# Cross-attention stage: the Pool engine's per-tile schedule of low-half query, weight and layer-norm work

A Trainium2 kernel in raw Bass, reviewed for correctness before it was run.

## The reference

~~~python
import numpy as np
import jax
import jax.numpy as jnp
def _softmax(x, axis=-1):
    return jax.nn.softmax(x, axis=axis)
def _gelu(x):
    return jax.nn.gelu(x, approximate=True)
def _silu(x):
    return jax.nn.silu(x)
def _sigmoid(x):
    return jax.nn.sigmoid(x)
def _layernorm(x, axis=-1, eps=1e-05):
    m = jnp.mean(x, axis=axis, keepdims=True)
    v = jnp.var(x, axis=axis, keepdims=True)
    return (x - m) / jnp.sqrt(v + eps)
def _scatter_add(tgt, idx, src, axis=0):
    return tgt.at[idx].add(src)
def _segment_sum(src, seg, n):
    return jax.ops.segment_sum(src, seg, n)
kernel_name = 'mk_decoder_postln_d1_seqx_r8_f8f59e'
def setup_inputs(seed: int=0):
    np.random.seed(seed)
    _w = jnp.asarray
    def _rec_inputs():
        import jax
        import jax.numpy as jnp
        _rk = jax.random.key(seed)
        x = 0.0002279 + 0.9999 * jax.random.normal(jax.random.fold_in(_rk, 1), (16, 100, 128), jnp.float32)
        _lenS = 100 - jax.random.randint(jax.random.fold_in(_rk, 7), (16,), 0, max(1, 100 // 4) + 1, jnp.int32)
        _lenS2 = 1444 - jax.random.randint(jax.random.fold_in(_rk, 8), (16,), 0, max(1, 1444 // 4) + 1, jnp.int32)
        _ctx_1024P = jax.random.normal(jax.random.fold_in(_rk, 11), (16, 16, 128), jnp.float32)
        _ctx_1024c = jax.random.dirichlet(jax.random.fold_in(_rk, 511), 0.3 * jnp.ones((16,), jnp.float32), (16, 1444))
        _ctx_1024t = jnp.einsum('bsk,bkd->bsd', _ctx_1024c, _ctx_1024P)
        _ctx_1024t = _ctx_1024t * jax.lax.rsqrt(jnp.mean(jnp.square(_ctx_1024t)) + 1e-12) * 0.953939
        ctx_1024 = -0.000392918 + 0.999932 * (_ctx_1024t + 0.3 * jax.random.normal(jax.random.fold_in(_rk, 611), (16, 1444, 128), jnp.float32))
        fside_Bx16_0 = 0.119436 + 0.907674 * jax.random.normal(jax.random.fold_in(_rk, 12), (16, 16), jnp.float32)
        return (x, ctx_1024, fside_Bx16_0)
    x, ctx_1024, fside_Bx16_0 = _rec_inputs()
    def _L0_attn_setup():
        import jax, jax.numpy as jnp
        import numpy as np
        EPS = 1e-06
        LN3 = 1.0986122886681098
        ROPE_BASE = 10000.0
        def exact_rmsnorm(x, g):
            ms = jnp.mean(jnp.square(x), axis=-1, keepdims=True)
            return x * jax.lax.rsqrt(ms + EPS) * g
        def ternary_rope(t):
            S, D = (t.shape[-2], t.shape[-1])
            half = D // 2
            inv_freq = 1.0 / ROPE_BASE ** (jnp.arange(half, dtype=jnp.float32) / half)
            ang = jnp.arange(S, dtype=jnp.float32)[:, None] * inv_freq[None, :]
            cos = jnp.round(jnp.cos(ang))
            sin = jnp.round(jnp.sin(ang))
            cos = jnp.concatenate([cos, cos], axis=-1)
            sin = jnp.concatenate([sin, sin], axis=-1)
            rot = jnp.concatenate([-t[..., half:], t[..., :half]], axis=-1)
            return t * cos + rot * sin
        def ternary_softmax(x, axis=-1):
            return jax.nn.softmax(x * LN3, axis=axis)
        key = jax.random.key(seed)
        ks = jax.random.split(key, 6)
        B, S, D = (4, 512, 128)
        x = jax.random.normal(ks[0], (B, S, D), dtype=jnp.float32)
        g_norm = jnp.ones((D,), dtype=jnp.float32)
        w_qkv = jax.random.normal(ks[1], (D, 3 * D), dtype=jnp.float32) * 0.02
        b_qkv = jnp.zeros((3 * D,), dtype=jnp.float32)
        w_proj = jax.random.normal(ks[2], (D, D), dtype=jnp.float32) * 0.02
        b_proj = jnp.zeros((D,), dtype=jnp.float32)
        return {'x': x, 'g_norm': g_norm, 'w_qkv': w_qkv, 'b_qkv': b_qkv, 'w_proj': w_proj, 'b_proj': b_proj}
    _L0_attn_all = _L0_attn_setup()
    _L0_attn_in = {k: v for k, v in _L0_attn_all.items() if k in ('g_norm', 'w_qkv', 'b_qkv', 'w_proj', 'b_proj')}
    del _L0_attn_all
    def _L0_xattn_setup():
        import jax, jax.numpy as jnp
        import numpy as np
        DIM = 128
        HEADS = 16
        DIM_HEAD = 64
        INNER = HEADS * DIM_HEAD
        EPS = 1e-05
        def layernorm(x, w, b):
            mu = jnp.mean(x, axis=-1, keepdims=True)
            var = jnp.mean(jnp.square(x - mu), axis=-1, keepdims=True)
            return (x - mu) * jax.lax.rsqrt(var + EPS) * w + b
        key = jax.random.key(seed)
        ks = jax.random.split(key, 9)
        b, n1, n2 = (4, 512, 32)
        x = jax.random.normal(ks[0], (b, n1, DIM), dtype=jnp.float32)
        latents = jax.random.normal(ks[1], (b, n2, DIM), dtype=jnp.float32)
        shift = jax.random.normal(ks[2], (b, HEADS), dtype=jnp.float32)
        scale = jax.random.normal(ks[3], (b, HEADS), dtype=jnp.float32)
        s = 1.0 / np.sqrt(DIM)
        Wq = jax.random.normal(ks[4], (DIM, INNER), dtype=jnp.float32) * s
        Wkv = jax.random.normal(ks[5], (DIM, 2 * INNER), dtype=jnp.float32) * s
        Wout = jax.random.normal(ks[6], (INNER, DIM), dtype=jnp.float32) * (1.0 / np.sqrt(INNER))
        ln1_w = jnp.ones((DIM,), jnp.float32)
        ln1_b = jnp.zeros((DIM,), jnp.float32)
        ln2_w = jnp.ones((DIM,), jnp.float32)
        ln2_b = jnp.zeros((DIM,), jnp.float32)
        return {'x': x, 'latents': latents, 'shift': shift, 'scale': scale, 'ln1_w': ln1_w, 'ln1_b': ln1_b, 'ln2_w': ln2_w, 'ln2_b': ln2_b, 'Wq': Wq, 'Wkv': Wkv, 'Wout': Wout}
    _L0_xattn_all = _L0_xattn_setup()
    _L0_xattn_in = {k: v for k, v in _L0_xattn_all.items() if k in ('ln1_w', 'ln1_b', 'ln2_w', 'ln2_b', 'Wq', 'Wkv', 'Wout')}
    del _L0_xattn_all
    def _L0_ffn_setup():
        import jax, jax.numpy as jnp
        import numpy as np
        H = 8
        KD = 128
        TOPK = 8
        NUM_KEYS = 32
        N_EXPERTS = NUM_KEYS * NUM_KEYS
        N_DIM = 128
        BN_EPS = 1e-05
        def gelu_new(x):
            c = jnp.sqrt(jnp.asarray(2.0 / jnp.pi, x.dtype))
            return 0.5 * x * (1.0 + jnp.tanh(c * (x + 0.044715 * x * x * x)))
        key = jax.random.key(seed)
        ks = jax.random.split(key, 5)
        b, s = (2, 128)
        x = jax.random.normal(ks[0], (b, s, N_DIM), dtype=jnp.float32)
        w_q = jax.random.normal(ks[1], (N_DIM, 2 * H * KD), dtype=jnp.float32) * 0.02
        bn_gamma = jnp.ones((2 * H * KD,), dtype=jnp.float32)
        bn_beta = jnp.zeros((2 * H * KD,), dtype=jnp.float32)
        keys = jax.random.normal(ks[2], (H, NUM_KEYS, 2, KD), dtype=jnp.float32) * 0.02
        down_embed = jax.random.normal(ks[3], (N_EXPERTS, N_DIM), dtype=jnp.float32) * 0.02
        up_embed = jax.random.normal(ks[4], (N_EXPERTS, N_DIM), dtype=jnp.float32) * 0.02
        return {'x': x, 'w_q': w_q, 'bn_gamma': bn_gamma, 'bn_beta': bn_beta, 'keys': keys, 'down_embed': down_embed, 'up_embed': up_embed}
    _L0_ffn_all = _L0_ffn_setup()
    _L0_ffn_in = {k: v for k, v in _L0_ffn_all.items() if k in ('w_q', 'bn_gamma', 'bn_beta', 'keys', 'down_embed', 'up_embed')}
    del _L0_ffn_all
    return {'x': x, 'ctx_1024': ctx_1024, 'fside_Bx16_0': fside_Bx16_0, 'L0_attn_g_norm': _L0_attn_in['g_norm'], 'L0_attn_w_qkv': _L0_attn_in['w_qkv'], 'L0_attn_b_qkv': _L0_attn_in['b_qkv'], 'L0_attn_w_proj': _L0_attn_in['w_proj'], 'L0_attn_b_proj': _L0_attn_in['b_proj'], 'L0_xattn_ln1_w': _L0_xattn_in['ln1_w'], 'L0_xattn_ln1_b': _L0_xattn_in['ln1_b'], 'L0_xattn_ln2_w': _L0_xattn_in['ln2_w'], 'L0_xattn_ln2_b': _L0_xattn_in['ln2_b'], 'L0_xattn_Wq': _L0_xattn_in['Wq'], 'L0_xattn_Wkv': _L0_xattn_in['Wkv'], 'L0_xattn_Wout': _L0_xattn_in['Wout'], 'L0_ffn_w_q': _L0_ffn_in['w_q'], 'L0_ffn_bn_gamma': _L0_ffn_in['bn_gamma'], 'L0_ffn_bn_beta': _L0_ffn_in['bn_beta'], 'L0_ffn_keys': _L0_ffn_in['keys'], 'L0_ffn_down_embed': _L0_ffn_in['down_embed'], 'L0_ffn_up_embed': _L0_ffn_in['up_embed']}
def reference(x, ctx_1024, fside_Bx16_0, L0_attn_g_norm, L0_attn_w_qkv, L0_attn_b_qkv, L0_attn_w_proj, L0_attn_b_proj, L0_xattn_ln1_w, L0_xattn_ln1_b, L0_xattn_ln2_w, L0_xattn_ln2_b, L0_xattn_Wq, L0_xattn_Wkv, L0_xattn_Wout, L0_ffn_w_q, L0_ffn_bn_gamma, L0_ffn_bn_beta, L0_ffn_keys, L0_ffn_down_embed, L0_ffn_up_embed):
    import jax
    import jax.numpy as jnp
    def _L0_attn_ref(x, g_norm, w_qkv, b_qkv, w_proj, b_proj):
        import jax, jax.numpy as jnp
        import numpy as np
        EPS = 1e-06
        LN3 = 1.0986122886681098
        ROPE_BASE = 10000.0
        def exact_rmsnorm(x, g):
            ms = jnp.mean(jnp.square(x), axis=-1, keepdims=True)
            return x * jax.lax.rsqrt(ms + EPS) * g
        def ternary_rope(t):
            S, D = (t.shape[-2], t.shape[-1])
            half = D // 2
            inv_freq = 1.0 / ROPE_BASE ** (jnp.arange(half, dtype=jnp.float32) / half)
            ang = jnp.arange(S, dtype=jnp.float32)[:, None] * inv_freq[None, :]
            cos = jnp.round(jnp.cos(ang))
            sin = jnp.round(jnp.sin(ang))
            cos = jnp.concatenate([cos, cos], axis=-1)
            sin = jnp.concatenate([sin, sin], axis=-1)
            rot = jnp.concatenate([-t[..., half:], t[..., :half]], axis=-1)
            return t * cos + rot * sin
        def ternary_softmax(x, axis=-1):
            return jax.nn.softmax(x * LN3, axis=axis)
        D = x.shape[-1]
        scale = 1.0 / jnp.sqrt(jnp.float32(D))
        residual = x
        h = exact_rmsnorm(x, g_norm)
        qkv = h @ w_qkv + b_qkv
        q, k, v = jnp.split(qkv, 3, axis=-1)
        q = ternary_rope(q)
        k = ternary_rope(k)
        scores = jnp.einsum('bsd,btd->bst', q, k) * scale
        attn = ternary_softmax(scores, axis=-1)
        o = jnp.einsum('bst,btd->bsd', attn, v)
        return o @ w_proj + b_proj + residual
    def _L0_xattn_ref(x, latents, shift, scale, ln1_w, ln1_b, ln2_w, ln2_b, Wq, Wkv, Wout):
        import jax, jax.numpy as jnp
        import numpy as np
        DIM = 128
        HEADS = 16
        DIM_HEAD = 64
        INNER = HEADS * DIM_HEAD
        EPS = 1e-05
        def layernorm(x, w, b):
            mu = jnp.mean(x, axis=-1, keepdims=True)
            var = jnp.mean(jnp.square(x - mu), axis=-1, keepdims=True)
            return (x - mu) * jax.lax.rsqrt(var + EPS) * w + b
        b = x.shape[0]
        xn = layernorm(x, ln1_w, ln1_b)
        ln = layernorm(latents, ln2_w, ln2_b)
        q = ln @ Wq
        kv = xn @ Wkv
        k, v = jnp.split(kv, 2, axis=-1)
        q = q.reshape(b, -1, HEADS, DIM_HEAD)
        k = k.reshape(b, -1, HEADS, DIM_HEAD)
        v = v.reshape(b, -1, HEADS, DIM_HEAD)
        q = q * (1.0 + scale[:, None, :, None]) + shift[:, None, :, None]
        attn_scale = DIM_HEAD ** (-0.5)
        qk = jnp.einsum('bihd,bjhd->bhij', q.astype(jnp.float32), k.astype(jnp.float32)) * attn_scale
        attn = jax.nn.softmax(qk, axis=-1).astype(v.dtype)
        out = jnp.einsum('bhij,bjhd->bihd', attn, v)
        out = out.reshape(b, -1, INNER)
        return out @ Wout
    def _L0_ffn_ref(x, w_q, bn_gamma, bn_beta, keys, down_embed, up_embed):
        import jax, jax.numpy as jnp
        import numpy as np
        H = 8
        KD = 128
        TOPK = 8
        NUM_KEYS = 32
        N_EXPERTS = NUM_KEYS * NUM_KEYS
        N_DIM = 128
        BN_EPS = 1e-05
        def gelu_new(x):
            c = jnp.sqrt(jnp.asarray(2.0 / jnp.pi, x.dtype))
            return 0.5 * x * (1.0 + jnp.tanh(c * (x + 0.044715 * x * x * x)))
        b, n, d = x.shape
        q = jnp.einsum('bnd,de->bne', x, w_q)
        mean = jnp.mean(q, axis=(0, 1))
        var = jnp.var(q, axis=(0, 1))
        q = (q - mean) * jax.lax.rsqrt(var + BN_EPS) * bn_gamma + bn_beta
        q = q.reshape(b, n, 2, H, KD).transpose(2, 0, 1, 3, 4)
        sim = jnp.einsum('pbnhd,hkpd->pbnhk', q, keys)
        sx, ix = jax.lax.top_k(sim[0], TOPK)
        sy, iy = jax.lax.top_k(sim[1], TOPK)
        all_scores = (sx[..., :, None] + sy[..., None, :]).reshape(b, n, H, TOPK * TOPK)
        all_indices = (ix[..., :, None] * NUM_KEYS + iy[..., None, :]).reshape(b, n, H, TOPK * TOPK)
        scores, pk = jax.lax.top_k(all_scores, TOPK)
        indices = jnp.take_along_axis(all_indices, pk, axis=-1)
        wd = down_embed[indices]
        wu = up_embed[indices]
        h = jnp.einsum('bnd,bnhkd->bnhk', x, wd)
        h = gelu_new(h)
        h = jax.nn.softmax(scores, axis=-1) * h
        out = jnp.einsum('bnhk,bnhkd->bnd', h, wu)
        return out
    x = _layernorm(x + _L0_attn_ref(x, L0_attn_g_norm, L0_attn_w_qkv, L0_attn_b_qkv, L0_attn_w_proj, L0_attn_b_proj), axis=-1)
    x = _layernorm(x + _L0_xattn_ref(ctx_1024, x, fside_Bx16_0, fside_Bx16_0, L0_xattn_ln1_w, L0_xattn_ln1_b, L0_xattn_ln2_w, L0_xattn_ln2_b, L0_xattn_Wq, L0_xattn_Wkv, L0_xattn_Wout), axis=-1)
    x = _layernorm(x + _L0_ffn_ref(x, L0_ffn_w_q, L0_ffn_bn_gamma, L0_ffn_bn_beta, L0_ffn_keys, L0_ffn_down_embed, L0_ffn_up_embed), axis=-1)
    return x
_drawn_inputs = setup_inputs
def setup_inputs(seed=0):
    import zlib
    import numpy as np
    out = dict(_drawn_inputs(seed))
    spreads = {'L0_attn_g_norm': (1.0, 0.6),
     'L0_attn_b_qkv': (0.0, 0.767),
     'L0_attn_b_proj': (0.0, 0.1),
     'L0_xattn_ln1_w': (1.0, 0.2),
     'L0_xattn_ln1_b': (0.0, 0.1),
     'L0_xattn_ln2_w': (1.0, 0.2),
     'L0_xattn_ln2_b': (0.0, 0.314),
     'L0_ffn_bn_gamma': (1.0, 0.6),
     'L0_ffn_bn_beta': (0.0, 0.8)}
    factors = {'L0_attn_w_qkv': 8.0,
     'L0_attn_w_proj': 4.821,
     'L0_ffn_w_q': 8.0,
     'L0_ffn_keys': 8.0,
     'L0_ffn_down_embed': 8.0,
     'L0_ffn_up_embed': 8.0}
    for name, (base, spread) in spreads.items():
        noise = np.random.default_rng([zlib.crc32(name.encode()), seed]).standard_normal(out[name].shape)
        drawn = base * np.exp(spread * noise) if base else spread * noise
        out[name] = jnp.asarray(drawn.astype(out[name].dtype))
    for name, factor in factors.items():
        out[name] = (out[name] * factor).astype(out[name].dtype)
    return out
~~~

## The kernel before

This version failed with a data race:

~~~text
RaceCondition: Single-core race (core 0)
WRITE(q_lo0) without proper synchronization with prior op WRITE(q_lo0) which is Pool instruction #48, but this WRITE is only synchronized with Pool instructions through #44.
Prior Instruction I-1507 :  PL TensorTensor wait:S[q_hi_done]>=1 out=[dt.float16@q_lo0_set:[[1600, 128], [1, 400]]] in=[dt.float32@q32_set:[[1600, 128], [1, 400]], dt.float16@q_hi0_set:[[1600, 128], [1, 400]]] op=AluOpType.subtract  update:S[q_lo_done]++1
Current Instruction I-1518 :  PL TensorTensor wait:S[q_hi_done]>=1 out=[dt.float16@q_lo0_set:[[1600, 128], [1, 400]]] in=[dt.float32@q32_set:[[1600, 128], [1, 400]], dt.float16@q_hi0_set:[[1600, 128], [1, 400]]] op=AluOpType.subtract  update:S[q_lo_done]++1
~~~

Parts that the change does not touch are left out, as marked.

~~~python
from contextlib import ExitStack
import concourse.bass as bass
from concourse import mybir
F32 = mybir.dt.float32
F16 = mybir.dt.float16
BF16 = mybir.dt.bfloat16
U32 = mybir.dt.uint32
ALU = mybir.AluOpType
ACT = mybir.ActivationFunctionType
AX_X = mybir.AxisListType.X
P = 128
B, S, D = 16, 100, 128
NT = B * S
G = 4
NG = B // G
T = 1444
TF = T // P
TR = T - TF * P
NTILE = TF + 1
H, DH = 16, 64
HQ = H * S
PW = NTILE * P
NM = (HQ + P - 1) // P
LN3 = 1.0986122886681098
ATT_SCALE = LN3 / float(D) ** 0.5
EPS_RMS, EPS = 1e-6, 1e-5
QA_SCALE = 64.0
HEADROOM = 6.0
FH, KEYS, KD, NE = 8, 32, 128, 1024
NB = 2 * FH
def front(nc, a, m, ps):
    with ExitStack() as ctx:
        def sb(name, shape, dt=F32):
            return ctx.enter_context(nc.sbuf_tensor(name, shape, dt))
        def sem(name):
            return ctx.enter_context(nc.semaphore(name))
# ... lines 37 to 155 left out
        LD_ATT, LD_FOLD = 16 * 19, 16 * 6
# ... lines 157 to 420 left out
class Batch:
    def __init__(self, i, off):
        self.i, self.off = i, off
    def val(self, coef, const):
        v = coef * self.off + const
        return v if self.i is None else self.i * (2 * coef) + v
    def next(self, n=1):
        return Batch(self.i, self.off + n)
# ... lines 429 to 459 left out
def context_stats(dve, c, bt, part):
    if part == 0:
        dve.wait_ge(c.ctx_ld[bt.par], bt.val(16, 32 - 16 * bt.par))
        if bt.off >= 2:
            dve.wait_ge(c.xh_done, bt.val(1, -1))
            dve.wait_ge(c.ctx_rstd, bt.val(1, 0))
    if part < 3:
        for n in range(4 * part, 4 * part + 4):
            r = rows_of(n)
            ins = dve.bn_stats(c.cst[0:r, n, :], c.raw[bt.par][0:r, n, :])
        if part == 2:
            ins.then_inc(c.ctx_stat, 1)
    else:
        dve.wait_ge(c.ctx_stat, bt.val(3, 1))
        dve.sem_inc(c.dve_waited, 1)
        for n in range(NTILE):
            r = rows_of(n)
            ins = dve.bn_aggr(c.cmv[bt.par][0:r, n, :], c.cst[0:r, n, :])
        ins.then_inc(c.ctx_stat, 1)
        dve.wait_ge(c.ctx_stat, bt.val(3, 2))
        if bt.off >= 1:
            dve.wait_ge(c.ctx_rstd, bt.val(1, 0))
        dve.tensor_scalar(c.cve[:, :], c.cmv[bt.par][:, :, 1], EPS, None, ALU.add).then_inc(c.ctx_stat, 1)
def context_rstd(pool, c, nhalf, bt):
    pool.wait_ge(c.ctx_stat, bt.val(3, 3))
    if bt.off >= 2:
        pool.wait_ge(c.xh_done, bt.val(1, -1))
    pool.tensor_tensor(out=c.crs[bt.par][:, :], in0=c.cve[:, :], in1=nhalf[:, 0:NTILE], op=ALU.pow).then_inc(c.ctx_rstd, 1)
def context_norm(dve, c, bt, part):
    if part == 0:
        dve.wait_ge(c.ctx_rstd, bt.val(1, 1))
        if bt.off >= 1:
            dve.wait_ge(c.xa_lo_done, bt.val(1, 0))
    for n in range(4 * part, 4 * part + 4):
        r = rows_of(n)
        ins = dve.tensor_scalar(c.xh[0:r, n, 1:D], c.raw[bt.par][0:r, n, 1:D], c.cmv[bt.par][0:r, n, 0:1],
                                c.crs[bt.par][0:r, n:n + 1], ALU.subtract, ALU.mult)
    if part == 2:
        ins.then_inc(c.xh_done, 1)
def context_hi(act, c, bt):
    act.wait_ge(c.xh_done, bt.val(1, 1))
    if bt.off >= 2:
        act.wait_ge(c.pv_done, NM * (bt.off - 1))
    act.activation(c.xa_hi[bt.par][:, :, :], c.xh[:, :, :], ACT.Copy).then_inc(c.xa_hi_done, 1)
def context_lo(pool, c, bt):
    pool.wait_ge(c.xa_hi_done, bt.val(1, 1))
    if bt.off >= 2:
        pool.wait_ge(c.pv_done, NM * (bt.off - 1))
    pool.tensor_tensor(out=c.xa_lo[bt.par][:, :, :], in0=c.xh[:, :, :], in1=c.xa_hi[bt.par][:, :, :],
                       op=ALU.subtract).then_inc(c.xa_lo_done, 1)
def rows_of(n):
    return P if n < TF else TR
LAG = 5
RING = 6
E_BUF, P_BUF, N_BUF = 2, 3, 4
LAST = HQ - (NM - 1) * P
GROUPS = (NM + 1) // 2
ALL_TILES = B * NM
POOL_LO = (1, 4, 7, 10)
Q_SLOTS = (0, 2, 4, 7)
Y_SLOTS = (10, 12, NM + 1, NM + 3, NM + 5, NM + 6)
Y_HEADS = tuple(tuple(range(h, min(h + 3, H))) for h in range(0, H, 3))
DRAIN = LAG + 3
def tile_cols(i):
    return slice(i * P, min((i + 1) * P, HQ))
def tile_rows(i):
    return slice(0, P) if i < NM - 1 else slice(P - LAST, P)
def tile_first_query(i):
    return min(i * P, HQ - P)
def lo_of(t):
    b, i = divmod(t, NM)
    pool = b * len(POOL_LO) + sum(k <= i for k in POOL_LO)
    return pool if i in POOL_LO else t + 1 - pool
def jobs_of(t):
    if t < 0:
        return [("q", 0, g) for g in range(4)] if t == -1 else []
    b, i = divmod(t, NM)
    out = []
    for g, s in enumerate(Y_SLOTS):
        if i == s % NM and 0 <= b - s // NM < B:
            out.append(("Y", b - s // NM, g))
    for g, s in enumerate(Q_SLOTS):
        if i == s and b + 1 < B:
            out.append(("q", b + 1, g))
    return out
JOBS = [j for t in range(-1, ALL_TILES + DRAIN) for j in jobs_of(t)]
def job_number(job):
    return JOBS.index(job)
def taken_of(k):
    return sum(j[0] == JOBS[k][0] for j in JOBS[:k + 1])
def group_end(t):
    return t % NM % 2 == 1 or t % NM == NM - 1
def group_number(t):
    return t // NM * GROUPS + t % NM // 2
def cross(nc, a, m, ps):
    with ExitStack() as ctx:
        def sb(name, shape, dt=F32):
            return ctx.enter_context(nc.sbuf_tensor(name, shape, dt))
        def sem(name):
            return ctx.enter_context(nc.semaphore(name))
        nhalf = m["nhalf"]
        w2h, sc1, kb, x1, x2 = m["w2h"], m["sc1"], m["kb"], m["x1"], m["x2"]
        qa_hi, qa_lo, ln_hi, ln_lo = m["qa_hi"], m["qa_lo"], m["ln_hi"], m["ln_lo"]
        xT_hi = [sb(f"xT_hi{i}", [D, PW], F16) for i in range(2)]
        xT_lo = [sb(f"xT_lo{i}", [D, PW], F16) for i in range(2)]
        sc_cur, kb_cur = sb("sc_cur", [D, H]), sb("kb_cur", [D, H])
        q32 = sb("q32", [D, HQ])
        q_hi = [sb(f"q_hi{i}", [D, HQ], F16) for i in range(2)]
        q_lo = [sb(f"q_lo{i}", [D, HQ], F16) for i in range(2)]
        nmax, bias = sb("nmax", [P, N_BUF]), sb("bias", [P, N_BUF])
        e32 = [sb(f"e32_{i}", [P, T]) for i in range(E_BUF)]
        p = [sb(f"p{i}", [P, 2, PW], F16) for i in range(P_BUF)]
        pT = sb("pT", [P, RING, 2 * NTILE, P], F16)
        uT = sb("uT", [D, HQ])
        ry = sb("ry", [S, H])
        acc = sb("acc", [S, D])
        yst, ymv, yve, yrs = sb("yst", [S, 6]), sb("ymv", [S, 2]), sb("yve", [S, 1]), sb("yrs", [S, 1])
        cx = m["context"]
        xa_hi, xa_lo, xh_done, xa_hi_done, xa_lo_done, pv_done, dve_waited = (
            cx.xa_hi, cx.xa_lo, cx.xh_done, cx.xa_hi_done, cx.xa_lo_done, cx.pv_done, cx.dve_waited)
        pad_done, cur_done = sem("pad_done"), sem("cur_done")
        q_hi_done, q_lo_done = sem("q_hi_done"), sem("q_lo_done")
        job_rdy, q_taken, y_taken = sem("job_rdy"), sem("q_taken"), sem("y_taken")
        s_rdy, max_done, bias_done = sem("s_rdy"), sem("max_done"), sem("bias_done")
        e_done, hi_done, lo_dve, lo_pool = sem("e_done"), sem("hi_done"), sem("lo_dve"), sem("lo_pool")
        xT_ld, pT_ld = sem("xT_ld"), sem("pT_ld")
        u_done, y_chain, y_norm, y_rstd = (sem(n) for n in ("u_done", "y_chain", "y_norm", "y_rstd"))
        block = ctx.enter_context(nc.Block())
        def score_banks(t):
            k = 3 * (t % 2)
            return ps[:, k:k + 3, :].rearrange("p a c -> p (a c)")
        def value_bank(t):
            at = group_number(t) % 2 * 2 * P + t % NM % 2 * P
            return ps[:, 6, at:at + tile_cols(t % NM).stop - tile_cols(t % NM).start]
        job_bank = ps[:, 7, :]
        @block.sync
        def _(sp):
            def turn_context(b, half, made):
                sp.wait_ge(made, b + 1)
                if b >= 2:
                    sp.wait_ge(s_rdy, NM * (b - 1))
                dst, src = ((xT_hi, xa_hi), (xT_lo, xa_lo))[half]
                sp.dma_start_transpose(dst[b % 2][:, :].rearrange("d (n q) -> d n q", q=P),
                                       src[b % 2][:, :, :].rearrange("q n d -> q (n d)")).then_inc(xT_ld, 16)
            def turn_weights(t):
                rows = tile_rows(t % NM)
                sp.wait_ge(lo_pool if t % NM in POOL_LO else lo_dve, lo_of(t))
                if t >= RING:
                    sp.wait_ge(pv_done, t - RING + 1)
                sp.dma_start_transpose(pT[:, t % RING, :, 0:rows.stop - rows.start],
                                       p[t % P_BUF][rows, :, :].rearrange("q h k -> q (h k)")).then_inc(pT_ld, 16)
            sp.wait_ge(xh_done, 1)
            context_load(sp, cx, a, Batch(None, 2))
            turn_context(0, 0, xa_hi_done)
            turn_context(0, 1, xa_lo_done)
            sp.wait_ge(pad_done, P_BUF)
            for t in range(ALL_TILES):
                b, i = divmod(t, NM)
                turn_weights(t)
                if i == 6 and b + 3 < B:
                    sp.wait_ge(xh_done, b + 2)
                    context_load(sp, cx, a, Batch(None, b + 3))
                if i == 7 and b + 1 < B:
                    turn_context(b + 1, 0, xa_hi_done)
                if i == 8 and b + 1 < B:
                    turn_context(b + 1, 1, xa_lo_done)
        @block.gpsimd
        def _(pool):
            def current(b):
                if b:
                    pool.wait_ge(q_taken, 4 * b)
                pool.tensor_copy(sc_cur[:, :], sc1[:, b, :])
                pool.tensor_copy(kb_cur[:, :], kb[:, b, :]).then_inc(cur_done, 1)
            def queries_lo(b, g):
                cols = slice(g * 4 * S, (g + 1) * 4 * S)
                pool.wait_ge(q_hi_done, 4 * b + g + 1)
                if b >= 2:
                    pool.wait_ge(s_rdy, NM * (b - 1))
                pool.tensor_tensor(out=q_lo[b % 2][:, cols], in0=q32[:, cols], in1=q_hi[b % 2][:, cols],
                                   op=ALU.subtract).then_inc(q_lo_done, 1)
            def low_half(t):
                rows = tile_rows(t % NM)
                pool.wait_ge(hi_done, t + 1)
                pool.tensor_tensor(out=p[t % P_BUF][rows, 1, 0:T], in0=e32[t % E_BUF][rows, :], in1=p[t % P_BUF][rows, 0, 0:T],
                                   op=ALU.subtract).then_inc(lo_pool, 1)
            def y_rstd_pow(b):
                pool.wait_ge(y_norm, 4 * b + 3)
                pool.tensor_tensor(out=yrs[:, :], in0=yve[:, :], in1=nhalf[0:S, 0:1], op=ALU.pow).then_inc(y_rstd, 1)
            current(0)
            for k in range(P_BUF):
                pool.memset(p[k][:, :, T:PW], 0.0).then_inc(pad_done, 1)
            for g in range(4):
                queries_lo(0, g)
            for t in range(ALL_TILES + DRAIN):
                b, i = divmod(t, NM)
                more = b + 1 < B
                if i == 0 and more:
                    current(b + 1)
                if t < ALL_TILES and i in POOL_LO:
                    low_half(t)
                for kind, of, g in jobs_of(t - 1):
                    if kind == "q":
                        queries_lo(of, g)
                    elif g == len(Y_SLOTS) - 1:
                        y_rstd_pow(of)
                if i == 4 and more:
                    context_rstd(pool, cx, nhalf, Batch(None, b + 1))
                if i == 8 and more:
                    context_lo(pool, cx, Batch(None, b + 1))
        @block.scalar
        def _(act):
            def exponent(t):
                rows = tile_rows(t % NM)
                act.wait_ge(bias_done, t + 1)
                if t >= E_BUF:
                    act.wait_ge(lo_pool if (t - E_BUF) % NM in POOL_LO else lo_dve, lo_of(t - E_BUF))
                act.activation(e32[t % E_BUF][rows, :], score_banks(t)[rows, 0:T], ACT.Exp,
                               bias=bias[rows, t % N_BUF:t % N_BUF + 1]).then_inc(e_done, 1)
            def high_half(t):
                rows = tile_rows(t % NM)
                if t >= P_BUF:
                    act.wait_ge(pT_ld, 16 * (t - P_BUF + 1))
                act.wait_ge(e_done, t + 1)
                act.activation(p[t % P_BUF][rows, 0, 0:T], e32[t % E_BUF][rows, :], ACT.Copy).then_inc(hi_done, 1)
            def take_values(t):
                b, i = divmod(t, NM)
                act.wait_ge(pv_done, t + 1)
                if b and i == 1:
                    act.wait_ge(job_rdy, job_number(("Y", b - 1, len(Y_SLOTS) - 1)) + 1)
                at = group_number(t) % 2 * 2 * P
                cols = slice(i // 2 * 2 * P, tile_cols(i).stop)
                act.activation(uT[:, cols], ps[:, 6, at:at + cols.stop - cols.start], ACT.Copy).then_inc(u_done, 1)
            def take_queries(b, g):
                act.wait_ge(cur_done, b + 1)
                if b:
                    act.wait_ge(q_lo_done, 4 * (b - 1) + g + 1)
                act.wait_ge(job_rdy, job_number(("q", b, g)) + 1)
                for j in range(4):
                    h = 4 * g + j
                    ins = act.activation(q32[:, h * S:(h + 1) * S], job_bank[:, j * S:(j + 1) * S], ACT.Identity,
                                         bias=kb_cur[:, h:h + 1], scale=sc_cur[:, h:h + 1])
                ins.then_inc(q_taken, 1)
            def queries_hi(b, g):
                cols = slice(g * 4 * S, (g + 1) * 4 * S)
                if b >= 2:
                    act.wait_ge(s_rdy, NM * (b - 1))
                act.wait_ge(q_taken, 4 * b + g + 1)
                act.activation(q_hi[b % 2][:, cols], q32[:, cols], ACT.Copy).then_inc(q_hi_done, 1)
            for g in range(4):
                take_queries(0, g)
                queries_hi(0, g)
            for t in range(ALL_TILES + DRAIN):
                b, i = divmod(t, NM)
                if t < ALL_TILES:
                    exponent(t)
                v = t - 1 - LAG
                if 0 <= v < ALL_TILES and group_end(v):
                    take_values(v)
                asked = [j for j in jobs_of(t - 1) if j[0] == "q"] if t else []
                for _, of, g in asked:
                    take_queries(of, g)
                if t < ALL_TILES:
                    high_half(t)
                for _, of, g in asked:
                    queries_hi(of, g)
                if i == 7 and b + 1 < B:
                    context_hi(act, cx, Batch(None, b + 1))
        @block.vector
        def _(dve):
            def maximum(t):
                rows, k = tile_rows(t % NM), t % N_BUF
                dve.wait_ge(s_rdy, t + 1)
                if t >= N_BUF:
                    dve.wait_ge(e_done, t - N_BUF + 1)
                dve.tensor_reduce(nmax[rows, k:k + 1], score_banks(t)[rows, 0:T], AX_X, ALU.max, negate=True).then_inc(max_done, 1)
                dve.wait_ge(max_done, t + 1)
                dve.tensor_scalar(bias[rows, k:k + 1], nmax[rows, k:k + 1], HEADROOM, None, ALU.add).then_inc(bias_done, 1)
            def low_half(t):
                rows = tile_rows(t % NM)
                dve.wait_ge(hi_done, t + 1)
                dve.tensor_tensor(out=p[t % P_BUF][rows, 1, 0:T], in0=e32[t % E_BUF][rows, :], in1=p[t % P_BUF][rows, 0, 0:T],
                                  op=ALU.subtract).then_inc(lo_dve, 1)
            def take_heads(b, g):
                hs = Y_HEADS[g]
                yv = job_bank[0:S, 0:len(hs) * (D + 1)].rearrange("s (h n) -> s h n", n=D + 1)
                dve.wait_ge(job_rdy, job_number(("Y", b, g)) + 1)
                if g == 0 and b:
                    dve.wait_ge(y_norm, 4 * b)
                dve.reciprocal(ry[:, hs[0]:hs[-1] + 1], yv[:, :, D]).then_inc(y_chain, 1)
                for j, h in enumerate(hs):
                    dve.wait_ge(y_chain, H * b + h + 1)
                    add = x1[:, b, :] if h == 0 else acc[:, :]
                    ins = dve.scalar_tensor_tensor(out=acc[:, :], in0=yv[:, j, 0:D], scalar=ry[:, h:h + 1], in1=add,
                                                   op0=ALU.mult, op1=ALU.add)
                    if j < len(hs) - 1:
                        ins.then_inc(y_chain, 1)
                    else:
                        ins.then_inc(y_taken, 1)
                if g == len(Y_SLOTS) - 1:
                    dve.wait_ge(y_taken, len(Y_SLOTS) * (b + 1))
                    dve.bn_stats(yst[:, :], acc[:, :]).then_inc(y_norm, 1)
                    dve.wait_ge(y_norm, 4 * b + 1)
                    dve.sem_inc(dve_waited, 1)
                    dve.bn_aggr(ymv[:, :], yst[:, :]).then_inc(y_norm, 1)
                    dve.wait_ge(y_norm, 4 * b + 2)
                    dve.tensor_scalar(yve[:, :], ymv[:, 1:2], EPS, None, ALU.add).then_inc(y_norm, 1)
            def layer_norm(b):
                dve.wait_ge(y_rstd, b + 1)
                dve.tensor_scalar(x2[:, b, :], acc[:, :], ymv[:, 0:1], yrs[:, 0:1], ALU.subtract, ALU.mult).then_inc(y_norm, 1)
            for t in range(ALL_TILES + DRAIN):
                b, i = divmod(t, NM)
                if t < ALL_TILES:
                    maximum(t)
                if 0 < t <= ALL_TILES and (t - 1) % NM not in POOL_LO:
                    low_half(t - 1)
                for kind, of, g in jobs_of(t - 1) if t else []:
                    if kind == "Y":
                        take_heads(of, g)
                if b + 1 < B:
                    if i < 4:
                        context_stats(dve, cx, Batch(None, b + 1), i)
                    if i in (5, 6, 7):
                        context_norm(dve, cx, Batch(None, b + 1), i - 5)
                if i == 8 and b or t == ALL_TILES + DRAIN - 1:
                    layer_norm(b - 1)
        @block.tensor
        def _(pe):
            def job(kind, b, g):
                k = job_number((kind, b, g))
                if k:
                    pe.wait_ge(q_taken if JOBS[k - 1][0] == "q" else y_taken, taken_of(k - 1))
                if kind == "q":
                    tokens = slice(b * S, (b + 1) * S)
                    for j in range(4):
                        out, h = job_bank[:, j * S:(j + 1) * S], 4 * g + j
                        pe.matmul(out, qa_hi[:, h, :], ln_hi[:, tokens], start=True, stop=False)
                        pe.matmul(out, qa_hi[:, h, :], ln_lo[:, tokens], start=False, stop=False)
                        last = pe.matmul(out, qa_lo[:, h, :], ln_hi[:, tokens], start=False, stop=True)
                else:
                    need = NM * b + min(-(-(Y_HEADS[g][-1] + 1) * S // P), NM) - 1
                    pe.wait_ge(u_done, group_number(need) + 1)
                    for j, h in enumerate(Y_HEADS[g]):
                        last = pe.matmul(job_bank[0:S, j * (D + 1):(j + 1) * (D + 1)], uT[:, h * S:(h + 1) * S], w2h[:, h, :],
                                         start=True, stop=True)
                last.then_inc(job_rdy, 1)
            def scores(t):
                b, i = divmod(t, NM)
                if i == 0:
                    pe.wait_ge(q_lo_done, 4 * (b + 1))
                    pe.wait_ge(xT_ld, 32 * (b + 1))
                if t >= 2:
                    pe.wait_ge(e_done, t - 1)
                q0 = tile_first_query(i)
                hi, lo = q_hi[b % 2][:, q0:q0 + P], q_lo[b % 2][:, q0:q0 + P]
                for c in range(0, T, 512):
                    keys = slice(c, min(c + 512, T))
                    out = score_banks(t)[:, keys]
                    pe.matmul(out, hi, xT_hi[b % 2][:, keys], start=True, stop=False)
                    pe.matmul(out, lo, xT_hi[b % 2][:, keys], start=False, stop=False)
                    last = pe.matmul(out, hi, xT_lo[b % 2][:, keys], start=False, stop=True)
                last.then_inc(s_rdy, 1)
            def values(t):
                b, i = divmod(t, NM)
                pe.wait_ge(pT_ld, 16 * (t + 1))
                if i % 2 == 0 and group_number(t) >= 2:
                    pe.wait_ge(u_done, group_number(t) - 1)
                out = value_bank(t)
                w = tile_cols(i).stop - tile_cols(i).start
                for n in range(NTILE):
                    hi, lo = xa_hi[b % 2][:, n, :], xa_lo[b % 2][:, n, :]
                    ph, pl = pT[:, t % RING, n, 0:w], pT[:, t % RING, NTILE + n, 0:w]
                    pe.matmul(out, hi, ph, start=n == 0, stop=False)
                    pe.matmul(out, lo, ph, start=False, stop=False)
                    last = pe.matmul(out, hi, pl, start=False, stop=n == NTILE - 1)
                last.then_inc(pv_done, 1)
            for g in range(4):
                job("q", 0, g)
            for t in range(ALL_TILES + DRAIN):
                if t < ALL_TILES:
                    scores(t)
                if 0 <= t - LAG < ALL_TILES:
                    values(t - LAG)
                for j in jobs_of(t):
                    job(*j)
STEP_TOK = 2 * P
NSTEP = -(-NT // STEP_TOK)
PAD = P + 4
def step_shape(i):
    left = NT - i * STEP_TOK
    return (2, P) if left >= STEP_TOK else (-(-left // P), min(left, P))
def ffn(nc, a, m, ps, out):
    with ExitStack() as ctx, ExitStack() as early:
        def sb(name, shape, dt=F32, until=ctx):
            return until.enter_context(nc.sbuf_tensor(name, shape, dt))
        def sem(name):
            return ctx.enter_context(nc.semaphore(name))
        ident, nhalf, x2 = m["ident"], m["nhalf"], m["x2"]
        NC = NE // P
        K8 = 8
        HK = FH * K8
        QP = 32
# ... lines 861 to 1044 left out
        def _(dve):
# ... lines 1046 to 1092 left out
            def norm_stats(i, part):
# ... lines 1094 to 1098 left out
                elif part == 1:
                    dve.wait_ge(z_done, 3 * i + 1)
                    dve.sem_inc(f_waited, 1)
                    for hf in range(nh):
                        ins = dve.bn_aggr(fmv[0:w, hf, :], fst[0:w, hf, :])
                else:
                    dve.wait_ge(z_done, 3 * i + 2)
                    ins = dve.tensor_scalar(fve[0:w, 0:nh], fmv[0:w, 0:nh, 1], EPS, None, ALU.add)
# ... lines 1107 to 1335 left out
def decoder(nc, a, out):
    with ExitStack() as whole, ExitStack() as part:
        def sb(name, shape, dt=F32, until=whole):
            return until.enter_context(nc.sbuf_tensor(name, shape, dt))
        ps = whole.enter_context(nc.psum_tensor("ps", [P, 8, 512], F32))
# ... lines 1341 to 1351 left out
        m["context"] = Context(lambda name, shape, dt=F32: sb(name, shape, dt, part), lambda name: whole.enter_context(nc.semaphore(name)))
# ... lines 1353 to 1356 left out
def kernel(**inputs):
# ... lines 1358 to 1379 left out
    for n, v in arrays.items():
        v = np.ascontiguousarray(v)
        feed[f"in_{n}"] = v
        aps[n] = nc.dram_tensor(f"in_{n}", v.shape, mybir.dt.from_np(v.dtype), kind="ExternalInput").ap()
    out = nc.dram_tensor("out_x", (B, S, D), F32, kind="ExternalOutput").ap()
# ... lines 1385 to 1388 left out
~~~

## The change

The cross-attention stage is an unrolled software pipeline over 208 query tiles. The next batch's query projection and the previous batch's output projection run as small "jobs" in one shared PSUM bank. Batch 0's query jobs are numbered as step -1 and handled in a prologue on every engine that takes query jobs, so Pool's main loop should only take up jobs from step 0 onward. The edit gives Pool's loop the same first-trip guard that the Scalar and Vector loops already use.

~~~diff
--- before.py
+++ after.py
@@ -656,9 +656,9 @@
                 if i == 0 and more:
                     current(b + 1)
                 if t < ALL_TILES and i in POOL_LO:
                     low_half(t)
-                for kind, of, g in jobs_of(t - 1):
+                for kind, of, g in jobs_of(t - 1) if t else []:
                     if kind == "q":
                         queries_lo(of, g)
                     elif g == len(Y_SLOTS) - 1:
                         y_rstd_pow(of)
~~~

## The check

The check is the build for the chip, then a run in the instruction-level simulator with its race detector on. The run must end, and the outputs must be finite and agree with the reference within bounds. The ways it can end:

A. it passes
B. a data race: two accesses to the same memory (SBUF, PSUM or DRAM) that nothing orders, a PSUM bank conflict among them
C. a semaphore race: a wait that different increments can meet, or an increment or clear that is not ordered with a wait and can change what the wait sees
D. deadlock or hang: instructions wait on each other for ever, whether the build finds the cycle, the simulator stops, or the run times out
E. NaN or inf turns up in an output or on the way
F. wrong values: finite, but they differ from the reference by more than the check allows
G. a read of memory that was never written or still holds another tile's data, or an access out of bounds
H. the build refuses the kernel: no space, an operand or instruction that the hardware rules do not allow, or a check of the builder such as low-precision accumulation
I. the chip stops the program with an error

## The review, before the run

**The reported race.** `jobs_of(-1)` returns the four batch-0 query jobs. Pool's prologue already runs `queries_lo(0, g)`, and at t=0 the old loop ran all four again. The new `jobs_of(t - 1) if t else []` matches Scalar (`if t else []`) and Vector. `q_lo_done` now rises exactly 4 per batch, which PE's `wait_ge(q_lo_done, 4 * (b + 1))` and Scalar's `4 * (b - 1) + g + 1` assume.

**q32, q_hi, q_lo.**
- Scalar rewrites q32 columns of group g only after Pool's previous `queries_lo` of that group, which itself waited for `q_hi_done`.
- q_hi and q_lo alternate by batch. Both writers wait `s_rdy >= NM * (b - 1)`, so the scores of batch b-2 are finished.
- `current(b)` waits `q_taken >= 4 * b` before replacing sc_cur and kb_cur.

**e32, p, pT.**
- `exponent(t)` waits for the low half of t-2, on `lo_pool` or `lo_dve`. For i=4, `lo_of` gives 4b+2 on Pool. For i=5 it gives t+1-(4b+2) on Vector. Both match the issue order.
- `high_half(t)` waits `pT_ld >= 16 * (t - 2)`, so transpose t-3 has released p[t%3].
- pT slot t%6 waits for `pv_done` of t-6.
- The pads are cleared once, and SP waits `pad_done >= 3`.

**Job bank 7.** Every job waits for its predecessor's `q_taken` or `y_taken`. Slots mod 13 are Y {10,12,1,3,5,6} and q {0,2,4,7}, so none coincide. `y_chain` gains 16 per batch (five groups of 3, one of 1), matching `H * b + h + 1`. `y_norm` gains 4 per batch.

**uT.** Y group needs are tiles 2, 4, 7, 9, 11 and 12. Their value groups are taken at Scalar steps 9, 11, 13, 15, 17 and 18, before PE slots 10, 12, 14, 16, 18 and 19. Group 0 of the next batch waits for the last Y job before overwriting uT.

**Deadlock.**
- SP's wait at i=6 for `xh_done >= b + 2` needs Vector step 13b+7. That step needs transposes only through 13b+3, all already issued.
- `context_hi` needs `pv_done >= 13b`, reached at PE step 13b+4.
- Pool step 13b+1 waits for `hi_done`. Scalar reaches that after `take_queries`, whose `cur_done` Pool gave at step 13b.
- The drain ends at t=215, where the last `layer_norm(15)` runs after its Pool power.

**Context buffers.** cst, cmv, cve, crs and xh reuse is covered by `ctx_rstd`, `xh_done` and `xa_lo_done`. Tile 11 fills only 36 rows. Initialisation of its other rows lies in code not shown.

**Numerics.** Exponentials are capped at e^6 = 403, inside fp16 range. The high/low split drops only low×low. Accumulation is fp32.

**Least trust: value bank 6.** PE writes group G+1 in one half while Scalar may read group G in the other. `u_done >= group_number(t) - 1` only orders G-2 against G, so the columns are disjoint but the bank is shared. The Trainium skill's page "PSUM — Partial Sum Buffer" says a PE write and a Scalar read of one bank and quadrant collide even at different columns. No line closes this. A detector that works by bank and happens-before would report it around t=7.

**Second doubt: `pT_ld`.** Up to three transposes share this semaphore in flight, with intermediate waits. The Trainium skill's page "DMA: Bandwidth & Descriptors" advises one semaphore per in-flight slot. All three leave one SP queue, so a check that treats a queue as ordered accepts them.

Both patterns are structural to the pipeline. The missing guard looks local to query work placed in a Pool loop where the first trip had not mattered. Everything that work touches balances, so passing is likelier than not, with bank 6 the main threat.

A 0.56, B 0.21, C 0.08, D 0.04, E 0.02, F 0.05, G 0.02, H 0.01, I 0.01

Forecast: A

## The result

The version failed with a semaphore race.

~~~text
SemaphoreRace: Activation (I-2050) waits for semaphore $178 pT_ld >= 16, which can be met by SP (I-755) (incremented it to 16) and also by SP (I-757) (incremented it to 32): on hardware the wait may pass after either.
~~~

## The repair

A later version passed the same check. Against the failing version:

~~~diff
--- before.py
+++ after.py
@@ -507,23 +507,24 @@
         pool.wait_ge(c.pv_done, NM * (bt.off - 1))
     pool.tensor_tensor(out=c.xa_lo[bt.par][:, :, :], in0=c.xh[:, :, :], in1=c.xa_hi[bt.par][:, :, :],
                        op=ALU.subtract).then_inc(c.xa_lo_done, 1)
 def rows_of(n):
     return P if n < TF else TR
 LAG = 5
 RING = 6
 E_BUF, P_BUF, N_BUF = 2, 3, 4
 LAST = HQ - (NM - 1) * P
-GROUPS = (NM + 1) // 2
+GT = 4
+GROUPS = -(-NM // GT)
 ALL_TILES = B * NM
 POOL_LO = (1, 4, 7, 10)
-Q_SLOTS = (0, 2, 4, 7)
-Y_SLOTS = (10, 12, NM + 1, NM + 3, NM + 5, NM + 6)
+Q_SLOTS = (2, 3, 7, 8)
+Y_SLOTS = (9, NM, NM + 1, NM + 4, NM + 5, NM + 6)
 Y_HEADS = tuple(tuple(range(h, min(h + 3, H))) for h in range(0, H, 3))
 DRAIN = LAG + 3
 def tile_cols(i):
     return slice(i * P, min((i + 1) * P, HQ))
 def tile_rows(i):
     return slice(0, P) if i < NM - 1 else slice(P - LAST, P)
 def tile_first_query(i):
     return min(i * P, HQ - P)
 def lo_of(t):
@@ -542,21 +543,21 @@
         if i == s and b + 1 < B:
             out.append(("q", b + 1, g))
     return out
 JOBS = [j for t in range(-1, ALL_TILES + DRAIN) for j in jobs_of(t)]
 def job_number(job):
     return JOBS.index(job)
 def taken_of(k):
     return sum(j[0] == JOBS[k][0] for j in JOBS[:k + 1])
 def group_end(t):
-    return t % NM % 2 == 1 or t % NM == NM - 1
+    return t % NM % GT == GT - 1 or t % NM == NM - 1
 def group_number(t):
-    return t // NM * GROUPS + t % NM // 2
+    return t // NM * GROUPS + t % NM // GT
 def cross(nc, a, m, ps):
     with ExitStack() as ctx:
         def sb(name, shape, dt=F32):
             return ctx.enter_context(nc.sbuf_tensor(name, shape, dt))
         def sem(name):
             return ctx.enter_context(nc.semaphore(name))
         nhalf = m["nhalf"]
         w2h, sc1, kb, x1, x2 = m["w2h"], m["sc1"], m["kb"], m["x1"], m["x2"]
         qa_hi, qa_lo, ln_hi, ln_lo = m["qa_hi"], m["qa_lo"], m["ln_hi"], m["ln_lo"]
@@ -576,44 +577,44 @@
         yst, ymv, yve, yrs = sb("yst", [S, 6]), sb("ymv", [S, 2]), sb("yve", [S, 1]), sb("yrs", [S, 1])
         cx = m["context"]
         xa_hi, xa_lo, xh_done, xa_hi_done, xa_lo_done, pv_done, dve_waited = (
             cx.xa_hi, cx.xa_lo, cx.xh_done, cx.xa_hi_done, cx.xa_lo_done, cx.pv_done, cx.dve_waited)
         pad_done, cur_done = sem("pad_done"), sem("cur_done")
         q_hi_done, q_lo_done = sem("q_hi_done"), sem("q_lo_done")
         job_rdy, q_taken, y_taken = sem("job_rdy"), sem("q_taken"), sem("y_taken")
         s_rdy, max_done, bias_done = sem("s_rdy"), sem("max_done"), sem("bias_done")
         e_done, hi_done, lo_dve, lo_pool = sem("e_done"), sem("hi_done"), sem("lo_dve"), sem("lo_pool")
-        xT_ld, pT_ld = sem("xT_ld"), sem("pT_ld")
+        xT_ld, pT_ld = sem("xT_ld"), [sem(f"pT_ld{i}") for i in range(RING)]
         u_done, y_chain, y_norm, y_rstd = (sem(n) for n in ("u_done", "y_chain", "y_norm", "y_rstd"))
         block = ctx.enter_context(nc.Block())
         def score_banks(t):
             k = 3 * (t % 2)
             return ps[:, k:k + 3, :].rearrange("p a c -> p (a c)")
         def value_bank(t):
-            at = group_number(t) % 2 * 2 * P + t % NM % 2 * P
-            return ps[:, 6, at:at + tile_cols(t % NM).stop - tile_cols(t % NM).start]
+            cols, at = tile_cols(t % NM), t % NM % GT * P
+            return ps[:, 6, at:at + cols.stop - cols.start]
         job_bank = ps[:, 7, :]
         @block.sync
         def _(sp):
             def turn_context(b, half, made):
                 sp.wait_ge(made, b + 1)
                 if b >= 2:
                     sp.wait_ge(s_rdy, NM * (b - 1))
                 dst, src = ((xT_hi, xa_hi), (xT_lo, xa_lo))[half]
                 sp.dma_start_transpose(dst[b % 2][:, :].rearrange("d (n q) -> d n q", q=P),
                                        src[b % 2][:, :, :].rearrange("q n d -> q (n d)")).then_inc(xT_ld, 16)
             def turn_weights(t):
                 rows = tile_rows(t % NM)
                 sp.wait_ge(lo_pool if t % NM in POOL_LO else lo_dve, lo_of(t))
                 if t >= RING:
                     sp.wait_ge(pv_done, t - RING + 1)
                 sp.dma_start_transpose(pT[:, t % RING, :, 0:rows.stop - rows.start],
-                                       p[t % P_BUF][rows, :, :].rearrange("q h k -> q (h k)")).then_inc(pT_ld, 16)
+                                       p[t % P_BUF][rows, :, :].rearrange("q h k -> q (h k)")).then_inc(pT_ld[t % RING], 16)
             sp.wait_ge(xh_done, 1)
             context_load(sp, cx, a, Batch(None, 2))
             turn_context(0, 0, xa_hi_done)
             turn_context(0, 1, xa_lo_done)
             sp.wait_ge(pad_done, P_BUF)
             for t in range(ALL_TILES):
                 b, i = divmod(t, NM)
                 turn_weights(t)
                 if i == 6 and b + 3 < B:
@@ -672,29 +673,28 @@
                 rows = tile_rows(t % NM)
                 act.wait_ge(bias_done, t + 1)
                 if t >= E_BUF:
                     act.wait_ge(lo_pool if (t - E_BUF) % NM in POOL_LO else lo_dve, lo_of(t - E_BUF))
                 act.activation(e32[t % E_BUF][rows, :], score_banks(t)[rows, 0:T], ACT.Exp,
                                bias=bias[rows, t % N_BUF:t % N_BUF + 1]).then_inc(e_done, 1)
             def high_half(t):
                 rows = tile_rows(t % NM)
                 if t >= P_BUF:
-                    act.wait_ge(pT_ld, 16 * (t - P_BUF + 1))
+                    act.wait_ge(pT_ld[(t - P_BUF) % RING], 16 * ((t - P_BUF) // RING + 1))
                 act.wait_ge(e_done, t + 1)
                 act.activation(p[t % P_BUF][rows, 0, 0:T], e32[t % E_BUF][rows, :], ACT.Copy).then_inc(hi_done, 1)
             def take_values(t):
                 b, i = divmod(t, NM)
                 act.wait_ge(pv_done, t + 1)
-                if b and i == 1:
+                if b and i < GT:
                     act.wait_ge(job_rdy, job_number(("Y", b - 1, len(Y_SLOTS) - 1)) + 1)
-                at = group_number(t) % 2 * 2 * P
-                cols = slice(i // 2 * 2 * P, tile_cols(i).stop)
-                act.activation(uT[:, cols], ps[:, 6, at:at + cols.stop - cols.start], ACT.Copy).then_inc(u_done, 1)
+                cols = slice(i // GT * GT * P, tile_cols(i).stop)
+                act.activation(uT[:, cols], ps[:, 6, 0:cols.stop - cols.start], ACT.Copy).then_inc(u_done, 1)
             def take_queries(b, g):
                 act.wait_ge(cur_done, b + 1)
                 if b:
                     act.wait_ge(q_lo_done, 4 * (b - 1) + g + 1)
                 act.wait_ge(job_rdy, job_number(("q", b, g)) + 1)
                 for j in range(4):
                     h = 4 * g + j
                     ins = act.activation(q32[:, h * S:(h + 1) * S], job_bank[:, j * S:(j + 1) * S], ACT.Identity,
                                          bias=kb_cur[:, h:h + 1], scale=sc_cur[:, h:h + 1])
@@ -706,19 +706,19 @@
                 act.wait_ge(q_taken, 4 * b + g + 1)
                 act.activation(q_hi[b % 2][:, cols], q32[:, cols], ACT.Copy).then_inc(q_hi_done, 1)
             for g in range(4):
                 take_queries(0, g)
                 queries_hi(0, g)
             for t in range(ALL_TILES + DRAIN):
                 b, i = divmod(t, NM)
                 if t < ALL_TILES:
                     exponent(t)
-                v = t - 1 - LAG
+                v = t - LAG
                 if 0 <= v < ALL_TILES and group_end(v):
                     take_values(v)
                 asked = [j for j in jobs_of(t - 1) if j[0] == "q"] if t else []
                 for _, of, g in asked:
                     take_queries(of, g)
                 if t < ALL_TILES:
                     high_half(t)
                 for _, of, g in asked:
                     queries_hi(of, g)
@@ -814,21 +814,21 @@
                 for c in range(0, T, 512):
                     keys = slice(c, min(c + 512, T))
                     out = score_banks(t)[:, keys]
                     pe.matmul(out, hi, xT_hi[b % 2][:, keys], start=True, stop=False)
                     pe.matmul(out, lo, xT_hi[b % 2][:, keys], start=False, stop=False)
                     last = pe.matmul(out, hi, xT_lo[b % 2][:, keys], start=False, stop=True)
                 last.then_inc(s_rdy, 1)
             def values(t):
                 b, i = divmod(t, NM)
-                pe.wait_ge(pT_ld, 16 * (t + 1))
-                if i % 2 == 0 and group_number(t) >= 2:
-                    pe.wait_ge(u_done, group_number(t) - 1)
+                pe.wait_ge(pT_ld[t % RING], 16 * (t // RING + 1))
+                if i % GT == 0 and t:
+                    pe.wait_ge(u_done, group_number(t))
                 out = value_bank(t)
                 w = tile_cols(i).stop - tile_cols(i).start
                 for n in range(NTILE):
                     hi, lo = xa_hi[b % 2][:, n, :], xa_lo[b % 2][:, n, :]
                     ph, pl = pT[:, t % RING, n, 0:w], pT[:, t % RING, NTILE + n, 0:w]
                     pe.matmul(out, hi, ph, start=n == 0, stop=False)
                     pe.matmul(out, lo, ph, start=False, stop=False)
                     last = pe.matmul(out, hi, pl, start=False, stop=n == NTILE - 1)
                 last.then_inc(pv_done, 1)
~~~

## Which parts matter

Each of these was run through the same check:

- only the part of the repair at lines 516 to 520 (from `GROUPS = (NM + 1) // 2`) of the failing version: failed with a semaphore race, as before
- the repair without its part at lines 592 to 593 (from `at = group_number(t) % 2 * 2 * P + t % NM % 2 * P`) of the failing version: gave wrong values ("output 0 (16, 100, 128): relative error 5.480e-01 (under 2e-2 is asked for); farthest at (0, 94, 1): 1.4758269786834717 for -3.865861177444458")
- the repair without its part at lines 687 to 691 (from `if b and i == 1:`) of the failing version: read memory that it had not written, or went out of bounds ("RuntimeError: Attempt to read data for sbuf tensor uT (id: 98) accessed memory that's potentially conflicting with /   - wv_t (line 34, ")

## Why

**The fault.** Every weight transpose adds 16 to one semaphore: `turn_weights(t)` ends with `.then_inc(pT_ld, 16)`. Two engines wait for intermediate values of it. Activation waits in `high_half(t)` with `act.wait_ge(pT_ld, 16 * (t - P_BUF + 1))`. PE waits in `values(t)` with `pe.wait_ge(pT_ld, 16 * (t + 1))`.

Activation's wait for 16 occurs only in `high_half(3)`, since 16 * (3 - 3 + 1) = 16. It is meant to say that transpose 0 has finished reading `p[0]`. Nothing holds later transposes back until then:

- `turn_weights(1)` waits for `lo_pool >= 1`. Pool's `low_half(1)` needs `hi_done >= 2`, and `high_half(1)` has no `pT_ld` wait because 1 < `P_BUF`.
- `turn_weights(2)` waits for `lo_dve >= 2`. Vector's `low_half(2)` needs `hi_done >= 3`, again without a `pT_ld` wait.
- `turn_weights(3)` needs `hi_done >= 4`, so it is the first transpose issued after Activation's wait.

Transposes 0, 1 and 2 can therefore be in flight together, and their increments can mix in filling the count. In code order, the message's increments to 16 and to 32 are transposes 0 and 1. The pattern recurs for later tiles, and PE's waits share it. The edit to Pool's loop removed the duplicate `queries_lo` calls and did not touch this.

**What cures it.** The repair makes `pT_ld` a list of `RING` = 6 semaphores. The increment goes to `pT_ld[t % RING]`, and both waits use the matching entry. The next increment of an entry belongs to transpose t+6, which is ordered behind both waits:

- `turn_weights(t+6)` waits for `pv_done >= t + 1`, so `values(t)` has passed its wait.
- It also needs the low half of tile t+6, hence `hi_done >= t + 7`. Activation reaches that only after `high_half(t+3)`, which waited for transpose t.

Each entry thus has at most one transpose in flight, and the wait can be met by that one alone. This is real ordering and does more than silence the check. The repair without its part at lines 592 to 593 keeps the split, and its run reached the comparison of outputs without a semaphore race.

**What is unrelated.** `GT`, the new `GROUPS`, the moved slots and the regrouping of bank 6 do not remove the race. The part at lines 516 to 520 alone, which holds the constants and the slots, failed as before; the regrouping of bank 6 was not run alone, but it adds no wait between transposes 0, 1 and 2.

The other two runs show that the regrouping parts need each other. With the old `value_bank`, tiles 0 and 2 of a four-tile group share columns, and odd groups start at column 256 while `take_values` reads from 0, so the values are wrong. With the old `take_values`, the first group ends at i=3 and copies only columns 256 to 511. Columns 0 to 255 of `uT` stay unwritten in batch 0, which fits the refused read. Neither result accuses the failing version, whose own grouping is consistent.

**Not settled.** The semaphore split alone was not run. In the failing version PE could write one half of bank 6 while Activation read the other. The repair closes this with `pe.wait_ge(u_done, group_number(t))` before each group after the first. Whether the check would have objected to the old order is unknown.

## On a chip

It can do harm on a chip: mixed increments of two transposes can reach 16 while transpose 0 is unfinished, so Activation may overwrite `p[0]` while it is being read, or PE may read a `pT` slot that has not landed. This rests on the code and on the Trainium skill's page "DMA: Bandwidth & Descriptors", which describes this filling of a shared count and reports stale data from it in one trn2 test program. No chip run of this kernel is shown.

## The review in hindsight

The review named the cause and forecast another letter. Its second doubt says "Up to three transposes share this semaphore in flight, with intermediate waits", and then closes with "so a check that treats a queue as ordered accepts them".

That the check orders a queue was assumed. The page it cited says the opposite of DMA hardware: completion is not FIFO per issuing engine, and a wait can pass early when two DMAs in flight share a semaphore. The description of case C, "a wait that different increments can meet", fits the three transposes exactly. Tracing `high_half(3)` against `turn_weights(1)` and `turn_weights(2)` would have shown that no wait separates the increments.

The statement "Both patterns are structural to the pipeline" is true, but it is no evidence that the check accepts them. The earlier report was about Pool's query work at its t=0 trip, and Activation's first `pT_ld` wait comes at t=3, so that failure vouched for nothing later.

Bank 6 got the least trust and C only 0.08. The unordered bank access is real in the code, but it was not what the check reported, and no run isolates it.

## What to carry to other kernels

For every wait on a DMA semaphore, list which DMAs can be in flight on it at that moment. Give each slot in flight its own semaphore, and check that the slot's next increment is ordered behind every wait on the previous one. A repair that removes the first reported race says nothing about waits reached later.
